# Whole ViT layer in raw Bass: patch embedding, image-masked attention, and top-2 MoE with f32r dispatch and combine, on hand-placed SBUF regions and semaphores

A Trainium2 kernel in raw Bass, reviewed for correctness before it was run.

## The reference

~~~python
import numpy as np
import jax
import jax.numpy as jnp
def _softmax(x, axis=-1):
    return jax.nn.softmax(x, axis=axis)
def _gelu(x):
    return jax.nn.gelu(x, approximate=True)
def _silu(x):
    return jax.nn.silu(x)
def _sigmoid(x):
    return jax.nn.sigmoid(x)
def _layernorm(x, axis=-1, eps=1e-05):
    m = jnp.mean(x, axis=axis, keepdims=True)
    v = jnp.var(x, axis=axis, keepdims=True)
    return (x - m) / jnp.sqrt(v + eps)
def _scatter_add(tgt, idx, src, axis=0):
    return tgt.at[idx].add(src)
def _segment_sum(src, seg, n):
    return jax.ops.segment_sum(src, seg, n)
kernel_name = 'mk_vit_tower_d1_tok_img1024_r4_765c38'
def setup_inputs(seed: int=0):
    np.random.seed(seed)
    _w = jnp.asarray
    def _rec_inputs():
        import jax
        import jax.numpy as jnp
        _rk = jax.random.key(seed)
        x = -0.00016672 + 0.999947 * jax.random.normal(jax.random.fold_in(_rk, 1), (16, 3, 96, 96), jnp.float32)
        return x
    x = _rec_inputs()
    def _L0_tok_setup():
        import jax, jax.numpy as jnp
        import numpy as np
        P = 16
        def _patchify(x):
            B, C, H, W = x.shape
            gh, gw = (H // P, W // P)
            x = x.reshape(B, C, gh, P, gw, P)
            x = x.transpose(0, 2, 4, 1, 3, 5)
            return x.reshape(B, gh * gw, C * P * P)
        key = jax.random.key(seed)
        k1, k2, k3, k4, k5 = jax.random.split(key, 5)
        B, C, S = (64, 3, 96)
        lin_in, lout = (P * P * C, 256)
        n_patches = (S // P) ** 2
        return {'x': jax.random.normal(k1, (B, C, S, S), dtype=jnp.float32), 'W': jax.random.normal(k2, (lout, lin_in), dtype=jnp.float32) * 0.02, 'b': jax.random.normal(k3, (lout,), dtype=jnp.float32) * 0.02, 'class_token': jax.random.normal(k4, (1, 1, lout), dtype=jnp.float32) * 0.02, 'pos_embedding': jax.random.normal(k5, (1, n_patches + 1, lout), dtype=jnp.float32) * 0.02}
    _L0_tok_all = _L0_tok_setup()
    _L0_tok_in = {k: v for k, v in _L0_tok_all.items() if k in ('W', 'b', 'class_token', 'pos_embedding')}
    del _L0_tok_all
    def _L0_attn_setup():
        import jax, jax.numpy as jnp
        import numpy as np
        N_HEAD = 16
        Q_DIM = 64
        V_DIM = 64
        WINDOW = 129
        DIL = 1
        key = jax.random.key(seed)
        ks = jax.random.split(key, 9)
        B, N, E = (1, 512, 256)
        s = 0.02
        return {'x': jax.random.normal(ks[0], (B, N, E), jnp.float32), 'Wq': jax.random.normal(ks[1], (E, N_HEAD * Q_DIM), jnp.float32) * s, 'bq': jax.random.normal(ks[2], (N_HEAD * Q_DIM,), jnp.float32) * s, 'Wk': jax.random.normal(ks[3], (E, N_HEAD * Q_DIM), jnp.float32) * s, 'bk': jax.random.normal(ks[4], (N_HEAD * Q_DIM,), jnp.float32) * s, 'Wv': jax.random.normal(ks[5], (E, N_HEAD * V_DIM), jnp.float32) * s, 'bv': jax.random.normal(ks[6], (N_HEAD * V_DIM,), jnp.float32) * s, 'Wo': jax.random.normal(ks[7], (N_HEAD * V_DIM, E), jnp.float32) * s, 'bo': jax.random.normal(ks[8], (E,), jnp.float32) * s}
    _L0_attn_all = _L0_attn_setup()
    _L0_attn_in = {k: v for k, v in _L0_attn_all.items() if k in ('Wq', 'bq', 'Wk', 'bk', 'Wv', 'bv', 'Wo', 'bo')}
    del _L0_attn_all
    def _L0_ffn_setup():
        import math
        import jax, jax.numpy as jnp
        import numpy as np
        D_MODEL = 256
        D_HIDDEN = 1024
        N_EXPERTS = 8
        TOP_K = 2
        CAPACITY_FACTOR = 1.25
        key = jax.random.key(seed)
        ks = jax.random.split(key, 8)
        s = 0.02
        x = jax.random.normal(ks[0], (4, 512, D_MODEL), dtype=jnp.float32)
        router_w = jax.random.normal(ks[1], (D_MODEL, N_EXPERTS), dtype=jnp.float32) * s
        router_b = jnp.zeros((N_EXPERTS,), dtype=jnp.float32)
        w1 = jax.random.normal(ks[2], (N_EXPERTS, D_MODEL, D_HIDDEN), dtype=jnp.float32) * s
        b1 = jnp.zeros((N_EXPERTS, D_HIDDEN), dtype=jnp.float32)
        w2 = jax.random.normal(ks[3], (N_EXPERTS, D_HIDDEN, D_MODEL), dtype=jnp.float32) * s
        b2 = jnp.zeros((N_EXPERTS, D_MODEL), dtype=jnp.float32)
        return {'x': x, 'router_w': router_w, 'router_b': router_b, 'w1': w1, 'b1': b1, 'w2': w2, 'b2': b2}
    _L0_ffn_all = _L0_ffn_setup()
    _L0_ffn_in = {k: v for k, v in _L0_ffn_all.items() if k in ('router_w', 'router_b', 'w1', 'b1', 'w2', 'b2')}
    del _L0_ffn_all
    return {'x': x, 'L0_tok_W': _L0_tok_in['W'], 'L0_tok_b': _L0_tok_in['b'], 'L0_tok_class_token': _L0_tok_in['class_token'], 'L0_tok_pos_embedding': _L0_tok_in['pos_embedding'], 'L0_attn_Wq': _L0_attn_in['Wq'], 'L0_attn_bq': _L0_attn_in['bq'], 'L0_attn_Wk': _L0_attn_in['Wk'], 'L0_attn_bk': _L0_attn_in['bk'], 'L0_attn_Wv': _L0_attn_in['Wv'], 'L0_attn_bv': _L0_attn_in['bv'], 'L0_attn_Wo': _L0_attn_in['Wo'], 'L0_attn_bo': _L0_attn_in['bo'], 'L0_ffn_router_w': _L0_ffn_in['router_w'], 'L0_ffn_router_b': _L0_ffn_in['router_b'], 'L0_ffn_w1': _L0_ffn_in['w1'], 'L0_ffn_b1': _L0_ffn_in['b1'], 'L0_ffn_w2': _L0_ffn_in['w2'], 'L0_ffn_b2': _L0_ffn_in['b2']}
def reference(x, L0_tok_W, L0_tok_b, L0_tok_class_token, L0_tok_pos_embedding, L0_attn_Wq, L0_attn_bq, L0_attn_Wk, L0_attn_bk, L0_attn_Wv, L0_attn_bv, L0_attn_Wo, L0_attn_bo, L0_ffn_router_w, L0_ffn_router_b, L0_ffn_w1, L0_ffn_b1, L0_ffn_w2, L0_ffn_b2):
    import jax
    import jax.numpy as jnp
    def _L0_tok_ref(x, W, b, class_token, pos_embedding):
        import jax, jax.numpy as jnp
        import numpy as np
        P = 16
        def _patchify(x):
            B, C, H, W = x.shape
            gh, gw = (H // P, W // P)
            x = x.reshape(B, C, gh, P, gw, P)
            x = x.transpose(0, 2, 4, 1, 3, 5)
            return x.reshape(B, gh * gw, C * P * P)
        patches = _patchify(x)
        proj = jnp.einsum('bnk,dk->bnd', patches, W) + b
        B = x.shape[0]
        cls = jnp.broadcast_to(class_token, (B, 1, proj.shape[-1]))
        out = jnp.concatenate([cls, proj], axis=1) + pos_embedding
        return out
    def _L0_attn_ref(x, Wq, bq, Wk, bk, Wv, bv, Wo, bo):
        import jax, jax.numpy as jnp
        import numpy as np
        N_HEAD = 16
        Q_DIM = 64
        V_DIM = 64
        WINDOW = 129
        DIL = 1
        B, N, E = x.shape
        Q = (x @ Wq + bq).reshape(B, N, N_HEAD, Q_DIM).transpose(0, 2, 1, 3)
        K = (x @ Wk + bk).reshape(B, N, N_HEAD, Q_DIM).transpose(0, 2, 1, 3)
        V = (x @ Wv + bv).reshape(B, N, N_HEAD, V_DIM).transpose(0, 2, 1, 3)
        scores = jnp.einsum('bhid,bhjd->bhij', Q, K)
        idx = jnp.arange(N)
        diff = idx[None, :] - idx[:, None]
        half = WINDOW // 2
        band = (jnp.abs(diff) <= half * DIL) & (diff % DIL == 0)
        columns = jnp.where(band[None, None], scores, jnp.float32(0.0))
        attn = jax.nn.softmax(columns, axis=-1)
        out = attn @ V
        out = out.transpose(0, 2, 1, 3).reshape(B, N, N_HEAD * V_DIM)
        return out @ Wo + bo
    def _L0_ffn_ref(x, router_w, router_b, w1, b1, w2, b2):
        import math
        import jax, jax.numpy as jnp
        import numpy as np
        D_MODEL = 256
        D_HIDDEN = 1024
        N_EXPERTS = 8
        TOP_K = 2
        CAPACITY_FACTOR = 1.25
        B, T, D = x.shape
        N = B * T
        E = N_EXPERTS
        capacity = max(1, math.ceil(N / E * CAPACITY_FACTOR))
        x_flat = x.reshape(N, D)
        logits = x_flat.astype(jnp.float32) @ router_w + router_b
        gates = jax.nn.softmax(logits, axis=-1)
        _, topk_idx = jax.lax.top_k(gates, TOP_K)
        expert_mask = jax.nn.one_hot(topk_idx, E, dtype=jnp.int32).sum(1)
        pos = jnp.cumsum(expert_mask, axis=0) - 1
        expert_mask = expert_mask * (pos < capacity)
        valid = expert_mask > 0
        pos_c = jnp.where(valid, pos, capacity)
        e_idx = jnp.broadcast_to(jnp.arange(E), (N, E))
        dispatched = x_flat[:, None, :] * valid[:, :, None].astype(x.dtype)
        buf = jnp.zeros((E, capacity + 1, D), x.dtype).at[e_idx.ravel(), pos_c.ravel()].add(dispatched.reshape(N * E, D))
        buf = buf[:, :capacity]
        h = jax.nn.gelu(jnp.einsum('ecd,edh->ech', buf, w1) + b1[:, None, :], approximate=False)
        out = jnp.einsum('ech,ehd->ecd', h, w2) + b2[:, None, :]
        pos_g = jnp.minimum(pos_c, capacity - 1)
        gathered = out[e_idx, pos_g]
        weights = (gates * valid).astype(x.dtype)
        y = jnp.einsum('ned,ne->nd', gathered, weights)
        return y.reshape(B, T, D)
    h = _L0_tok_ref(x, L0_tok_W, L0_tok_b, L0_tok_class_token, L0_tok_pos_embedding)
    h = h + _L0_attn_ref(_layernorm(h, axis=-1), L0_attn_Wq, L0_attn_bq, L0_attn_Wk, L0_attn_bk, L0_attn_Wv, L0_attn_bv, L0_attn_Wo, L0_attn_bo)
    h = h + _L0_ffn_ref(_layernorm(h, axis=-1), L0_ffn_router_w, L0_ffn_router_b, L0_ffn_w1, L0_ffn_b1, L0_ffn_w2, L0_ffn_b2)
    return h
_drawn_inputs = setup_inputs
def setup_inputs(seed=0):
    import zlib
    import numpy as np
    out = dict(_drawn_inputs(seed))
    spreads = {'L0_ffn_router_b': (0.0, 0.285), 'L0_ffn_b1': (0.0, 0.584), 'L0_ffn_b2': (0.0, 0.1)}
    factors = {'L0_tok_class_token': 3.407, 'L0_attn_bq': 8.0, 'L0_attn_bk': 8.0}
    for name, (base, spread) in spreads.items():
        noise = np.random.default_rng([zlib.crc32(name.encode()), seed]).standard_normal(out[name].shape)
        drawn = base * np.exp(spread * noise) if base else spread * noise
        out[name] = jnp.asarray(drawn.astype(out[name].dtype))
    for name, factor in factors.items():
        out[name] = (out[name] * factor).astype(out[name].dtype)
    return out
~~~

## The kernel

A first version; none has passed the check yet.

The kernel runs the whole layer for 592 tokens on one core. All five engines are programmed directly, and one semaphore serves each producer–consumer edge. Attention packs three 37-token images into each 111-wide block and separates them with a bf16 mask matmul. The MoE builds one-hot slot matrices, then gathers and scatters tokens with f32r high/low matmul pairs. Expert weights stream into SBUF regions that earlier stages have finished with, so loads overlap compute.

~~~python
from contextlib import ExitStack
import concourse.bass as bass
from concourse import mybir
IMAGES, CHANNELS, SIDE, PATCH = 16, 3, 96, 16
GRID = SIDE // PATCH
SEQ = GRID * GRID + 1
TOKENS = IMAGES * SEQ
D = 256
DC = D // 128
PATCH_IN = CHANNELS * PATCH * PATCH
PC = PATCH_IN // 128
HEADS, HD = 16, 64
PAIRS = HEADS * HD // 128
EXPERTS, HIDDEN = 8, 1024
HC = HIDDEN // 128
CAP = -(-TOKENS * 5 // (EXPERTS * 4))
SLOTS = EXPERTS * CAP
HALF_SLOTS = SLOTS // 2
EMB_ROWS = SEQ + 2
TILES = [(s, min(128, TOKENS - s)) for s in range(0, TOKENS, 128)]
NT = len(TILES)
PER = 3
AT = [(s, min(PER * SEQ, TOKENS - s)) for s in range(0, TOKENS, PER * SEQ)]
W3 = PER * SEQ
HALF = TOKENS // 2
EPS = 1e-5
BIG = 2.0 ** 126
C_ID, C_TRI, C_ONE, C_SLOT, C_EXP, C_ML, C_MR, C_END = 0, 128, 256, 384, 480, 488, 600, 712
def build(nc, patches, wT, emb, emb_sel, consts, wq, wk, wv, bqk, bv, wo, bo, rw, rb, w1, b1, w2, b2, out):
    f32, f32r, bf16, u32 = mybir.dt.float32, mybir.dt.float32r, mybir.dt.bfloat16, mybir.dt.uint32
    ALU, ACT, AX = mybir.AluOpType, mybir.ActivationFunctionType, mybir.AxisListType
    ctx = ExitStack()
    with ctx:
        def sem(name):
            return ctx.enter_context(nc.semaphore(name))
        arena = ctx.enter_context(nc.sbuf_tensor("arena", [128, 212736 // 4], f32))
        base = nc.sbuf_base - 212736
        at = [base]
        def region(n_bytes):
            start = at[0]
            at[0] += -(-n_bytes // 32) * 32
            assert at[0] <= base + 212736
            return start
        def sb(name, shape, dt, offset=None):
            n_bytes = 2 if dt == bf16 else 4
            for n in shape[1:]:
                n_bytes *= n
            return nc.alloc_sbuf_tensor_at(name, shape, dt, offset=region(n_bytes) if offset is None else offset)
        EXPERT_BYTES = 4 * (DC * HIDDEN + HC * D)
        r_own = [region(EXPERT_BYTES), region(EXPERT_BYTES)]
        r_qkvw = region(4 * 3 * DC * 1024)
        r_patch = region(4 * (NT * PC * 128 + PC * D))
        r_v = region(4 * len(AT) * 1024)
        r_qk = region(4 * 2 * PAIRS * TOKENS)
        r_e = region(4 * 4 * 8 * W3)
        r_ot = region(4 * PAIRS * TOKENS)
        wqkv_sb = sb("wqkv_sb", [128, 3, DC, 1024], f32, r_qkvw)
        b2_sb = sb("b2_sb", [CAP, EXPERTS, D], f32, r_qkvw + EXPERT_BYTES)
        patches_sb = sb("patches_sb", [128, NT, PC, 128], f32, r_patch)
        wT_sb = sb("wT_sb", [128, PC, D], f32, r_patch + 4 * NT * PC * 128)
        v_sb = sb("v_sb", [W3, len(AT), 1024], f32, r_v)
        hidden_sb = sb("hidden_sb", [128, 2, HC, CAP], f32, r_v + EXPERT_BYTES)
        qT_sb = sb("qT_sb", [128, PAIRS, TOKENS], f32, r_qk)
        kT_sb = sb("kT_sb", [128, PAIRS, TOKENS], f32, r_qk + 4 * PAIRS * TOKENS)
        p_sb = sb("p_sb", [128, NT, EXPERTS, CAP], f32r, r_qk)
        pT_sb = sb("pT_sb", [CAP, EXPERTS, TOKENS], f32r, r_qk + 4 * PAIRS * TOKENS)
        e_sb = sb("e_sb", [W3, 2, 2, 4, W3], f32, r_e)
        eT_sb = sb("eT_sb", [W3, 2, 2, 4, W3], f32, r_e + 4 * 16 * W3)
        x_hi = sb("x_hi", [128, NT, D], f32r, r_e)
        x_lo = sb("x_lo", [128, NT, D], f32r, r_e + 4 * NT * D)
        oT_sb = sb("oT_sb", [128, PAIRS, TOKENS], f32, r_ot)
        xe_sb = sb("xe_sb", [128, DC, EXPERTS, CAP], f32, r_ot)
        y_at = r_ot + 4 * DC * SLOTS
        y_sb = sb("y_sb", [CAP, 2, D], f32, y_at)
        y_hi = sb("y_hi", [CAP, 2, D], f32r, y_at + 4 * 2 * D)
        y_lo = sb("y_lo", [CAP, 2, D], f32r, y_at + 4 * 4 * D)
        slot_at = r_own + [r_patch, r_qkvw, r_v] + r_own + [r_patch]
        w1_sb = [sb(f"w1_{e}", [128, DC, HIDDEN], f32, slot_at[e]) for e in range(EXPERTS)]
        w2_sb = [sb(f"w2_{e}", [128, HC, D], f32, slot_at[e] + 4 * DC * HIDDEN) for e in range(EXPERTS)]
        wo_sb = sb("wo_sb", [128, PAIRS, D], f32)
        bv_sb = sb("bv_sb", [W3, 1024], f32)
        bo_sb = sb("bo_sb", [128, D], f32)
        h_sb = sb("h_sb", [128, NT, D], f32)
        ln_sb = sb("ln_sb", [128, 2, D], f32)
        lnT_sb = sb("lnT_sb", [128, DC, TOKENS], f32)
        const_sb = sb("const_sb", [128, C_END], f32)
        maskL = sb("maskL", [128, W3], bf16)
        maskR = sb("maskR", [128, 4, W3], bf16)
        emb_sb = sb("emb_sb", [EMB_ROWS, D], f32)
        sel_sb = sb("sel_sb", [EMB_ROWS, TOKENS], f32)
        bqk_sb = sb("bqk_sb", [128, 2, PAIRS], f32)
        rw_sb = sb("rw_sb", [128, DC, EXPERTS], f32)
        rb_sb = sb("rb_sb", [1, EXPERTS], f32)
        b1_sb = sb("b1_sb", [128, EXPERTS, HC], f32)
        stats = sb("stats", [128, 2 * NT, 6], f32)
        mean_var = sb("mean_var", [128, 2 * NT, 2], f32)
        var_eps = sb("var_eps", [128, 2 * NT], f32)
        std = sb("std", [128, 2 * NT], f32)
        rstd = sb("rstd", [128, 2 * NT], f32)
        neg_max = sb("neg_max", [W3, 2, 2, 4], f32)
        row_sum = sb("row_sum", [W3, 2, 2, 4], f32)
        row_inv = sb("row_inv", [W3, 2, 2, 4], f32)
        logits = sb("logits", [128, NT, EXPERTS], f32)
        top8 = sb("top8", [128, NT, 8], f32)
        top_at = sb("top_at", [128, NT, 8], u32)
        top_atf = sb("top_atf", [128, NT, 2], f32)
        first = sb("first", [128, NT, EXPERTS], f32)
        chosen = sb("chosen", [128, NT, EXPERTS], f32)
        valid = sb("valid", [128, NT, EXPERTS], f32)
        slot = sb("slot", [128, NT, EXPERTS], f32)
        shifted = sb("shifted", [128, NT, EXPERTS], f32)
        gate_exp = sb("gate_exp", [128, NT, EXPERTS], f32)
        gate_sum = sb("gate_sum", [128, NT], f32)
        gate_inv = sb("gate_inv", [128, NT], f32)
        gates = sb("gates", [128, NT, EXPERTS], f32)
        slot_gate = sb("slot_gate", [CAP, EXPERTS], f32)
        bank = [ctx.enter_context(nc.psum_tensor(f"bank{i}", [128, 512], f32)) for i in range(8)]
        ident = const_sb[:, C_ID:C_ID + 128]
        before = const_sb[:, C_TRI:C_TRI + 128]
        ones = const_sb[:, C_ONE:C_ONE + 128]
        slot_no = const_sb[:, C_SLOT:C_SLOT + CAP]
        expert_no = const_sb[:, C_EXP:C_EXP + EXPERTS]
        const_in, emb_in, wT_in = sem("const_in"), sem("emb_in"), sem("wT_in")
        patches_in = [sem(f"patches_in{t}") for t in range(NT)]
        wv_in, wq_in, wk_in, bv_in, bqk_in = sem("wv_in"), sem("wq_in"), sem("wk_in"), sem("bv_in"), sem("bqk_in")
        wo_in, bo_in, router_in, b1_in, b2_in = sem("wo_in"), sem("bo_in"), sem("router_in"), sem("b1_in"), sem("b2_in")
        expert_in = [sem(f"expert_in{e}") for e in range(EXPERTS)]
        out_sent = sem("out_sent")
        patch_mm, ln_T, v_mm, qk_mm = sem("patch_mm"), sem("ln_T"), sem("v_mm"), sem("qk_mm")
        scores_mm, e_T, pv_mm, wo_mm = sem("scores_mm"), sem("e_T"), sem("pv_mm"), sem("wo_mm")
        router_mm, pos_mm, dispatch_mm, gate_mm = sem("router_mm"), sem("pos_mm"), sem("dispatch_mm"), sem("gate_mm")
        p_T, up_mm, down_mm, combine_mm, y_final = sem("p_T"), sem("up_mm"), sem("down_mm"), sem("combine_mm"), sem("y_final")
        h_ready, std_ready, lnT_ready, qk_ready = sem("h_ready"), sem("std_ready"), sem("lnT_ready"), sem("qk_ready")
        exp_ready, oT_ready, pT_ready, gate_exp_ready = sem("exp_ready"), sem("oT_ready"), sem("pT_ready"), sem("gate_exp_ready")
        xe0_ready, gelu_ready = sem("xe0_ready"), sem("gelu_ready")
        mask_ready, stats_ready, mv_ready, var_ready = sem("mask_ready"), sem("stats_ready"), sem("mv_ready"), sem("var_ready")
        rstd_ready, ln_ready, v_ready, max_ready = sem("rstd_ready"), sem("ln_ready"), sem("v_ready"), sem("max_ready")
        inv_ready, eT_ready, h2_ready = sem("inv_ready"), sem("eT_ready"), sem("h2_ready")
        x_hi_ready, x_lo_ready, zero_ready, logits_ready = sem("x_hi_ready"), sem("x_lo_ready"), sem("zero_ready"), sem("logits_ready")
        top_ready, top_at_ready, atf_ready, first_ready = sem("top_ready"), sem("top_at_ready"), sem("atf_ready"), sem("first_ready")
        chosen_ready, valid_ready, slot_ready, p_ready = sem("chosen_ready"), sem("valid_ready"), sem("slot_ready"), sem("p_ready")
        shifted_ready, gate_sum_ready, gate_inv_ready = sem("shifted_ready"), sem("gate_sum_ready"), sem("gate_inv_ready")
        gates_ready, xe1_ready, slot_gate_ready = sem("gates_ready"), sem("xe1_ready"), sem("slot_gate_ready")
        y_biased, y_hi_ready, y_ready, out_ready = sem("y_biased"), sem("y_hi_ready"), sem("y_ready"), sem("out_ready")
        hb_ready, norm_ready = sem("hb_ready"), sem("norm_ready")
        V_BANKS, QK_BANKS = [0, 1, 2], [3, 4, 7]
        GROUPS = [(o, a) for o in range(2) for a in range(len(AT))]
        NG = len(GROUPS)
        def score_bank(g, b):
            return bank[2 * (g % 2) + b]
        def out_bank(g):
            return bank[6 + g % 2]
        def lnT_bank(t):
            return bank[5 + t % 2]
        XE_BANKS = [[0, 1], [2, 7]]
        UP_BANKS = [4, 7]
        GATE_BANK = 3
        LOGIT_COLS, POS_COLS = slice(256, 256 + EXPERTS), slice(264, 264 + EXPERTS)
        block = ctx.enter_context(nc.Block())
        @block.sync
        def _(sp):
            sp.dma_start(const_sb[:, :], consts).then_inc(const_in, 16)
            sp.dma_start(patches_sb[:, 0, :, :], patches[:, 0, :, :]).then_inc(patches_in[0], 16)
            sp.dma_start(wT_sb[:, :, :], wT).then_inc(wT_in, 16)
            for t in range(1, NT):
                sp.dma_start(patches_sb[:, t, :, :], patches[:, t, :, :]).then_inc(patches_in[t], 16)
            for i, (w, s) in enumerate(((wv, wv_in), (wq, wq_in), (wk, wk_in))):
                i = (2, 0, 1)[i]
                sp.dma_start(wqkv_sb[:, i, :, :], w.rearrange("(c p) n -> p c n", p=128)).then_inc(s, 16)
            sp.dma_start(wo_sb[:, :, :], wo.rearrange("(c p) n -> p c n", p=128)).then_inc(wo_in, 16)
            def load_expert(e):
                sp.dma_start(w1_sb[e][:, :, :], w1[e].rearrange("(c p) n -> p c n", p=128)).then_inc(expert_in[e], 16)
                sp.dma_start(w2_sb[e][:, :, :], w2[e].rearrange("(c p) n -> p c n", p=128)).then_inc(expert_in[e], 16)
            load_expert(0)
            load_expert(1)
            sp.wait_ge(patch_mm, NT)
            load_expert(2)
            sp.wait_ge(v_mm, 2 * len(AT))
            sp.wait_ge(qk_mm, 4 * PAIRS)
            load_expert(3)
            sp.dma_start(b2_sb[:, :, :], b2.unsqueeze(0).to_broadcast([CAP, EXPERTS, D])).then_inc(b2_in, 16)
            sp.wait_ge(pv_mm, NG)
            load_expert(4)
            for e, used in ((5, 0), (6, 1), (7, 2)):
                sp.wait_ge(down_mm, used + 1)
                load_expert(e)
            for t, (s, n) in enumerate(TILES):
                sp.wait_ge(out_ready, t + 1)
                sp.dma_start(out[s:s + n, :], h_sb[0:n, t, :]).then_inc(out_sent, 16)
            sp.wait_ge(out_sent, 16 * NT)
        @block.gpsimd
        def _(pool):
            pool.dma_start(emb_sb[:, :], emb).then_inc(emb_in, 16)
            pool.dma_start(sel_sb[:, :], emb_sel).then_inc(emb_in, 16)
            pool.dma_start(bv_sb[:, :], bv.unsqueeze(0).to_broadcast([W3, 1024])).then_inc(bv_in, 16)
            pool.dma_start(bqk_sb[:, :, :], bqk).then_inc(bqk_in, 16)
            pool.dma_start(bo_sb[:, :], bo.unsqueeze(0).to_broadcast([128, D])).then_inc(bo_in, 16)
            pool.dma_start(rw_sb[:, :, :], rw.rearrange("(c p) n -> p c n", p=128)).then_inc(router_in, 16)
            pool.dma_start(rb_sb[:, :], rb.unsqueeze(0)).then_inc(router_in, 16)
            pool.dma_start(b1_sb[:, :, :], b1).then_inc(b1_in, 16)
            pool.wait_ge(bo_in, 16)
            for t, (s, n) in enumerate(TILES):
                pool.wait_ge(ln_ready, t + 1)
                pool.tensor_tensor(h_sb[0:n, t, :], h_sb[0:n, t, :], bo_sb[0:n, :], ALU.add).then_inc(hb_ready, 1)
            for g, (o, a) in enumerate(GROUPS):
                n = AT[a][1]
                for b in range(2):
                    pool.wait_ge(inv_ready, 2 * g + b + 1)
                    e = e_sb[0:n, g % 2, b, :, 0:n]
                    pool.tensor_tensor(e, e, row_inv[0:n, g % 2, b, :].unsqueeze(2).to_broadcast([n, 4, n]),
                                       ALU.mult).then_inc(norm_ready, 1)
        @block.scalar
        def _(act):
            def std_of(i, n):
                act.wait_ge(var_ready, i + 1)
                act.activation(std[0:n, i:i + 1], var_eps[0:n, i:i + 1], ACT.Sqrt).then_inc(std_ready, 1)
            def copy_lnT(i, t):
                s, n = TILES[t]
                act.wait_ge(ln_T, i + 1)
                act.activation(lnT_sb[:, :, s:s + n],
                               lnT_bank(t)[:, 0:D].rearrange("p (c n) -> p c n", c=DC)[:, :, 0:n],
                               ACT.Copy).then_inc(lnT_ready, 1)
            for t, (s, n) in enumerate(TILES):
                act.wait_ge(patch_mm, t + 1)
                act.activation(h_sb[0:n, t, :], bank[t][0:n, 0:D], ACT.Copy).then_inc(h_ready, 1)
                std_of(t, n)
                if t >= 1:
                    copy_lnT(t - 1, t - 1)
            copy_lnT(NT - 1, NT - 1)
            act.wait_ge(bqk_in, 16)
            for u in range(4 * PAIRS):
                pair, which, half = u // 4, u // 2 % 2, u % 2
                act.wait_ge(qk_mm, u + 1)
                dst = (qT_sb, kT_sb)[which]
                act.activation(dst[:, pair, half * HALF:(half + 1) * HALF], bank[QK_BANKS[u % 3]][:, 0:HALF],
                               ACT.Identity, bias=bqk_sb[:, which, pair:pair + 1]).then_inc(qk_ready, 1)
            def exps(g):
                n = AT[GROUPS[g][1]][1]
                if g >= 2:
                    act.wait_ge(e_T, 2 * (g - 1))
                for b in range(2):
                    act.wait_ge(max_ready, 2 * g + b + 1)
                    for j in range(4):
                        act.activation(e_sb[0:n, g % 2, b, j, 0:n], score_bank(g, b)[0:n, j * W3:j * W3 + n], ACT.Exp,
                                       bias=neg_max[0:n, g % 2, b, j:j + 1],
                                       accum_out=row_sum[0:n, g % 2, b, j:j + 1]).then_inc(exp_ready, 1)
            def copy_oT(g):
                o, a = GROUPS[g]
                s, n = AT[a]
                act.wait_ge(pv_mm, g + 1)
                act.activation(oT_sb[:, 4 * o:4 * o + 4, s:s + n],
                               out_bank(g)[:, 0:4 * W3].rearrange("p (j n) -> p j n", j=4)[:, :, 0:n],
                               ACT.Copy).then_inc(oT_ready, 1)
            for step in range(NG + 2):
                if step < NG:
                    exps(step)
                if step >= 2:
                    copy_oT(step - 2)
            for t, (s, n) in enumerate(TILES):
                std_of(NT + t, n)
                copy_lnT(NT + t, t)
            act.wait_ge(shifted_ready, 1)
            act.activation(gate_exp[:, :, :], shifted[:, :, :], ACT.Exp).then_inc(gate_exp_ready, 1)
            def copy_pT(t):
                s, n = TILES[t]
                for q in range(2):
                    act.wait_ge(p_T, 2 * t + q + 1)
                    act.activation(pT_sb[:, 4 * q:4 * q + 4, s:s + n],
                                   bank[5 + q][0:CAP, :].rearrange("p (e n) -> p e n", e=4)[:, :, 0:n],
                                   ACT.Copy).then_inc(pT_ready, 1)
            for t in range(NT - 1):
                copy_pT(t)
            act.wait_ge(dispatch_mm, NT)
            for half in range(2):
                act.activation(xe_sb[:, 0, 4 * half:4 * half + 4, :],
                               bank[XE_BANKS[0][half]][:, 0:HALF_SLOTS].rearrange("p (e c) -> p e c", e=4),
                               ACT.Copy).then_inc(xe0_ready, 1)
            copy_pT(NT - 1)
            act.wait_ge(b1_in, 16)
            for e in range(EXPERTS):
                if e >= 2:
                    act.wait_ge(down_mm, e - 1)
                for q in range(2):
                    act.wait_ge(up_mm, 2 * e + q + 1)
                    for k in range(4):
                        c = 4 * q + k
                        act.activation(hidden_sb[:, e % 2, c, :], bank[UP_BANKS[q]][:, k * CAP:(k + 1) * CAP],
                                       ACT.Gelu, bias=b1_sb[:, e, c:c + 1]).then_inc(gelu_ready, 1)
        @block.vector
        def _(dve):
            dve.wait_ge(const_in, 16)
            for j in range(4):
                dve.tensor_copy(maskR[:, j, :], const_sb[:, C_MR:C_MR + W3]).then_inc(mask_ready, 1)
            dve.tensor_copy(maskL[:, :], const_sb[:, C_ML:C_ML + W3]).then_inc(mask_ready, 1)
            dve.memset(logits[:, :, :], 0.0).then_inc(zero_ready, 1)
            dve.memset(top8[:, :, :], 0.0).then_inc(zero_ready, 1)
            def moments(i, t):
                n = TILES[t][1]
                dve.bn_stats(stats[0:n, i, :], h_sb[0:n, t, :]).then_inc(stats_ready, 1)
                dve.wait_ge(stats_ready, i + 1)
                dve.bn_aggr(mean_var[0:n, i, :], stats[0:n, i, :]).then_inc(mv_ready, 1)
                dve.wait_ge(mv_ready, i + 1)
                dve.tensor_scalar(var_eps[0:n, i:i + 1], mean_var[0:n, i, 1:2], EPS, None, ALU.add).then_inc(var_ready, 1)
            def normalise(i, t):
                n = TILES[t][1]
                dve.wait_ge(std_ready, i + 1)
                dve.reciprocal(rstd[0:n, i:i + 1], std[0:n, i:i + 1]).then_inc(rstd_ready, 1)
                dve.wait_ge(rstd_ready, i + 1)
                if i >= 2:
                    dve.wait_ge(ln_T, i - 1)
                if i >= NT + 2:
                    dve.wait_ge(x_lo_ready, i - NT - 1)
                dve.tensor_scalar(ln_sb[0:n, i % 2, :], h_sb[0:n, t, :], mean_var[0:n, i, 0:1],
                                  rstd[0:n, i:i + 1], ALU.subtract, ALU.mult).then_inc(ln_ready, 1)
            for t in range(NT):
                dve.wait_ge(h_ready, t + 1)
                moments(t, t)
                normalise(t, t)
            dve.wait_ge(bv_in, 16)
            for u in range(2 * len(AT)):
                a, half = u // 2, u % 2
                n = AT[a][1]
                dve.wait_ge(v_mm, u + 1)
                dve.tensor_tensor(v_sb[0:n, a, half * 512:(half + 1) * 512], bank[V_BANKS[u % 3]][0:n, :],
                                  bv_sb[0:n, half * 512:(half + 1) * 512], ALU.add).then_inc(v_ready, 1)
            def row_max(g):
                n = AT[GROUPS[g][1]][1]
                for b in range(2):
                    dve.wait_ge(scores_mm, 2 * g + b + 1)
                    if g >= 2:
                        dve.wait_ge(exp_ready, 8 * (g - 2) + 4 * (b + 1))
                    dve.tensor_reduce(neg_max[0:n, g % 2, b, :],
                                      score_bank(g, b)[0:n, 0:4 * W3].rearrange("p (j n) -> p j n", j=4)[:, :, 0:n],
                                      AX.X, ALU.max, negate=True).then_inc(max_ready, 1)
            def copy_eT(g):
                n = AT[GROUPS[g][1]][1]
                if g >= 2:
                    dve.wait_ge(pv_mm, g - 1)
                for b in range(2):
                    dve.wait_ge(e_T, 2 * g + b + 1)
                    dve.tensor_copy(eT_sb[0:n, g % 2, b, :, 0:n],
                                    bank[4 + b][0:n, 0:4 * W3].rearrange("p (j n) -> p j n", j=4)[:, :, 0:n])\
                       .then_inc(eT_ready, 1)
            def inverse_sums(g):
                n = AT[GROUPS[g][1]][1]
                for b in range(2):
                    dve.wait_ge(exp_ready, 8 * g + 4 * (b + 1))
                    if g >= 2:
                        dve.wait_ge(norm_ready, 2 * (g - 2) + b + 1)
                    dve.reciprocal(row_inv[0:n, g % 2, b, :], row_sum[0:n, g % 2, b, :]).then_inc(inv_ready, 1)
            for step in range(NG + 1):
                if step < NG:
                    row_max(step)
                if step >= 1:
                    copy_eT(step - 1)
                if step < NG:
                    inverse_sums(step)
            def residual(t):
                s, n = TILES[t]
                dve.wait_ge(wo_mm, t + 1)
                dve.wait_ge(hb_ready, t + 1)
                dve.tensor_tensor(h_sb[0:n, t, :], h_sb[0:n, t, :], bank[t][0:n, 0:D], ALU.add).then_inc(h2_ready, 1)
                dve.wait_ge(h2_ready, t + 1)
                moments(NT + t, t)
            def split_x(t):
                n = TILES[t][1]
                x = ln_sb[0:n, (NT + t) % 2, :]
                dve.wait_ge(ln_ready, NT + t + 1)
                dve.tensor_copy(x_hi[0:n, t, :], x).then_inc(x_hi_ready, 1)
                dve.wait_ge(x_hi_ready, t + 1)
                dve.tensor_tensor(x_lo[0:n, t, :], x, x_hi[0:n, t, :].bitcast(f32), ALU.subtract).then_inc(x_lo_ready, 1)
            def choose(t):
                n = TILES[t][1]
                dve.wait_ge(router_mm, t + 1)
                dve.wait_ge(zero_ready, 2)
                dve.tensor_copy(logits[0:n, t, :], bank[t][0:n, LOGIT_COLS]).then_inc(logits_ready, 1)
                dve.wait_ge(logits_ready, t + 1)
                dve.max(top8[0:n, t, :], logits[0:n, t, :]).then_inc(top_ready, 1)
                dve.wait_ge(top_ready, t + 1)
                dve.max_index(top_at[0:n, t, :], top8[0:n, t, :], logits[0:n, t, :]).then_inc(top_at_ready, 1)
                dve.wait_ge(top_at_ready, t + 1)
                dve.tensor_copy(top_atf[0:n, t, :], top_at[0:n, t, 0:2]).then_inc(atf_ready, 1)
                dve.wait_ge(atf_ready, t + 1)
                dve.tensor_scalar(first[0:n, t, :], expert_no[0:n, :], top_atf[0:n, t, 0:1], None,
                                  ALU.is_equal).then_inc(first_ready, 1)
                dve.wait_ge(first_ready, t + 1)
                dve.scalar_tensor_tensor(chosen[0:n, t, :], expert_no[0:n, :], top_atf[0:n, t, 1:2],
                                         first[0:n, t, :], ALU.is_equal, ALU.add).then_inc(chosen_ready, 1)
            def place(t):
                n = TILES[t][1]
                pos = bank[t][0:n, POS_COLS]
                dve.wait_ge(pos_mm, t + 1)
                dve.wait_ge(chosen_ready, t + 1)
                dve.scalar_tensor_tensor(valid[0:n, t, :], pos, float(CAP), chosen[0:n, t, :],
                                         ALU.is_lt, ALU.mult).then_inc(valid_ready, 1)
                dve.wait_ge(valid_ready, t + 1)
                dve.scalar_tensor_tensor(slot[0:n, t, :], pos, 1.0, valid[0:n, t, :],
                                         ALU.add, ALU.mult).then_inc(slot_ready, 1)
                dve.wait_ge(slot_ready, t + 1)
                dve.tensor_tensor(p_sb[0:n, t, :, :], slot_no[0:n, :].unsqueeze(1).to_broadcast([n, EXPERTS, CAP]),
                                  slot[0:n, t, :].unsqueeze(2).to_broadcast([n, EXPERTS, CAP]),
                                  ALU.is_equal).then_inc(p_ready, 1)
            residual(0)
            normalise(NT, 0)
            for t in range(1, NT):
                split_x(t - 1)
                residual(t)
                normalise(NT + t, t)
                choose(t - 1)
                if t >= 2:
                    place(t - 2)
            split_x(NT - 1)
            choose(NT - 1)
            place(NT - 2)
            place(NT - 1)
            dve.wait_ge(logits_ready, NT)
            dve.wait_ge(top_ready, NT)
            dve.tensor_tensor(shifted[:, :, :], logits[:, :, :], top8[:, :, 0:1].to_broadcast([128, NT, EXPERTS]),
                              ALU.subtract).then_inc(shifted_ready, 1)
            dve.wait_ge(gate_exp_ready, 1)
            dve.tensor_reduce(gate_sum[:, :], gate_exp[:, :, :], AX.X, ALU.add).then_inc(gate_sum_ready, 1)
            dve.wait_ge(gate_sum_ready, 1)
            dve.reciprocal(gate_inv[:, :], gate_sum[:, :]).then_inc(gate_inv_ready, 1)
            dve.wait_ge(gate_inv_ready, 1)
            dve.tensor_tensor(gates[:, :, :], gate_exp[:, :, :],
                              gate_inv[:, :].unsqueeze(2).to_broadcast([128, NT, EXPERTS]), ALU.mult).then_inc(gates_ready, 1)
            dve.wait_ge(dispatch_mm, NT)
            for half in range(2):
                dve.tensor_copy(xe_sb[:, 1, 4 * half:4 * half + 4, :],
                                bank[XE_BANKS[1][half]][:, 0:HALF_SLOTS].rearrange("p (e c) -> p e c", e=4))\
                   .then_inc(xe1_ready, 1)
            dve.wait_ge(gate_mm, 1)
            dve.tensor_copy(slot_gate[:, :], bank[GATE_BANK][0:CAP, 0:EXPERTS]).then_inc(slot_gate_ready, 1)
            dve.wait_ge(slot_gate_ready, 1)
            dve.wait_ge(b2_in, 16)
            for e in range(EXPERTS):
                dve.wait_ge(down_mm, e + 1)
                if e >= 2:
                    dve.wait_ge(y_ready, e - 1)
                dve.tensor_tensor(y_sb[:, e % 2, :], bank[5 + e % 2][0:CAP, 0:D], b2_sb[:, e, :],
                                  ALU.add).then_inc(y_biased, 1)
                dve.wait_ge(y_biased, e + 1)
                if e >= 2:
                    dve.wait_ge(combine_mm, e - 1)
                dve.tensor_scalar(y_hi[:, e % 2, :], y_sb[:, e % 2, :], slot_gate[:, e:e + 1], None,
                                  ALU.mult).then_inc(y_hi_ready, 1)
                dve.wait_ge(y_hi_ready, e + 1)
                dve.scalar_tensor_tensor(y_lo[:, e % 2, :], y_sb[:, e % 2, :], slot_gate[:, e:e + 1],
                                         y_hi[:, e % 2, :].bitcast(f32), ALU.mult, ALU.subtract).then_inc(y_ready, 1)
            for t, (s, n) in enumerate(TILES):
                dve.wait_ge(y_final, t // 2 + 1)
                dve.tensor_tensor(h_sb[0:n, t, :], h_sb[0:n, t, :], bank[t // 2][0:n, (t % 2) * D:(t % 2 + 1) * D],
                                  ALU.add).then_inc(out_ready, 1)
        @block.tensor
        def _(pe):
            mm = pe.matmul
            def embed(t):
                s, n = TILES[t]
                pe.wait_ge(patches_in[t], 16)
                for c in range(PC):
                    mm(bank[t][0:n, 0:D], patches_sb[:, t, c, 0:n], wT_sb[:, c, :], start=c == 0, stop=False)
                mm(bank[t][0:n, 0:D], sel_sb[:, s:s + n], emb_sb[:, :], start=False, stop=True).then_inc(patch_mm, 1)
            def transpose_ln(i, t):
                n = TILES[t][1]
                pe.wait_ge(ln_ready, i + 1)
                if t >= 2:
                    pe.wait_ge(lnT_ready, i - 1)
                for c in range(DC):
                    last = pe.transpose(lnT_bank(t)[:, c * 128:c * 128 + n], ln_sb[0:n, i % 2, c * 128:(c + 1) * 128],
                                        ident[0:n, 0:n])
                last.then_inc(ln_T, 1)
            def project_v(a):
                s, n = AT[a]
                pe.wait_ge(lnT_ready, (s + n - 1) // 128 + 1)
                for half in range(2):
                    u = 2 * a + half
                    if u >= 3:
                        pe.wait_ge(v_ready, u - 2)
                    for c in range(DC):
                        last = mm(bank[V_BANKS[u % 3]][0:n, :], lnT_sb[:, c, s:s + n],
                                  wqkv_sb[:, 2, c, half * 512:(half + 1) * 512], start=c == 0, stop=c == DC - 1)
                    last.then_inc(v_mm, 1)
            pe.wait_ge(const_in, 16)
            pe.wait_ge(wT_in, 16)
            pe.wait_ge(emb_in, 32)
            embed(0)
            for t in range(1, NT):
                embed(t)
                transpose_ln(t - 1, t - 1)
            pe.wait_ge(wv_in, 16)
            pe.wait_ge(h_ready, NT)
            project_v(0)
            project_v(1)
            transpose_ln(NT - 1, NT - 1)
            for a in range(2, len(AT)):
                project_v(a)
            pe.wait_ge(wq_in, 16)
            pe.wait_ge(wk_in, 16)
            for u in range(4 * PAIRS):
                pair, which, half = u // 4, u // 2 % 2, u % 2
                if u >= 3:
                    pe.wait_ge(qk_ready, u - 2)
                for c in range(DC):
                    last = mm(bank[QK_BANKS[u % 3]][:, 0:HALF], wqkv_sb[:, which, c, pair * 128:(pair + 1) * 128],
                              lnT_sb[:, c, half * HALF:(half + 1) * HALF], start=c == 0, stop=c == DC - 1)
                last.then_inc(qk_mm, 1)
            def scores(g):
                o, a = GROUPS[g]
                s, n = AT[a]
                for b in range(2):
                    if g >= 2:
                        pe.wait_ge(exp_ready, 8 * (g - 2) + 4 * (b + 1))
                    rows = slice(64 * b, 64 * b + 64)
                    masked = n > SEQ
                    if masked:
                        mm(score_bank(g, b)[0:n, 0:4 * W3], maskL[rows, :], maskR[rows, :, :].rearrange("p j n -> p (j n)"),
                           start=True, stop=False)
                    for j in range(4):
                        last = mm(score_bank(g, b)[0:n, j * W3:j * W3 + n], qT_sb[rows, 4 * o + j, s:s + n],
                                  kT_sb[rows, 4 * o + j, s:s + n], start=not masked, stop=j == 3 or not masked)
                    last.then_inc(scores_mm, 1)
            def transpose_e(g):
                n = AT[GROUPS[g][1]][1]
                for b in range(2):
                    pe.wait_ge(norm_ready, 2 * g + b + 1)
                    if g >= 1:
                        pe.wait_ge(eT_ready, 2 * (g - 1) + b + 1)
                    for j in range(4):
                        last = pe.transpose(bank[4 + b][0:n, j * W3:j * W3 + n], e_sb[0:n, g % 2, b, j, 0:n],
                                            ident[0:n, 0:n])
                    last.then_inc(e_T, 1)
            def weigh_v(g):
                o, a = GROUPS[g]
                n = AT[a][1]
                pe.wait_ge(eT_ready, 2 * g + 2)
                if g >= 2:
                    pe.wait_ge(oT_ready, g - 1)
                for j in range(4):
                    for b in range(2):
                        head = 2 * (4 * o + j) + b
                        last = mm(out_bank(g)[64 * b:64 * b + 64, j * W3:j * W3 + n],
                                  v_sb[0:n, a, head * HD:(head + 1) * HD], eT_sb[0:n, g % 2, b, j, 0:n],
                                  start=True, stop=True)
                last.then_inc(pv_mm, 1)
            def project_out(t):
                s, n = TILES[t]
                pe.wait_ge(oT_ready, len(AT) + (s + n - 1) // W3 + 1)
                pe.wait_ge(exp_ready, 8 * (NG - 2) if t == 0 else 8 * NG)
                if t == 4:
                    pe.wait_ge(eT_ready, 2 * NG)
                for c in range(PAIRS):
                    last = mm(bank[t][0:n, 0:D], oT_sb[:, c, s:s + n], wo_sb[:, c, :], start=c == 0, stop=c == PAIRS - 1)
                last.then_inc(wo_mm, 1)
            def route(t):
                s, n = TILES[t]
                pe.wait_ge(lnT_ready, NT + t + 1)
                for c in range(DC):
                    mm(bank[t][0:n, LOGIT_COLS], lnT_sb[:, c, s:s + n], rw_sb[:, c, :], start=c == 0, stop=False)
                mm(bank[t][0:n, LOGIT_COLS], ones[0:1, 0:n], rb_sb[:, :], start=False, stop=True).then_inc(router_mm, 1)
            def count(t):
                n = TILES[t][1]
                pe.wait_ge(chosen_ready, t + 1)
                for u in range(t):
                    mm(bank[t][0:n, POS_COLS], ones[:, 0:n], chosen[:, u, :], start=u == 0, stop=False)
                mm(bank[t][0:n, POS_COLS], before[0:n, 0:n], chosen[0:n, t, :], start=t == 0, stop=True).then_inc(pos_mm, 1)
            def dispatch(t):
                n = TILES[t][1]
                pe.wait_ge(p_ready, t + 1)
                pe.wait_ge(x_lo_ready, t + 1)
                for c in range(DC):
                    for half in range(2):
                        for part in (x_hi, x_lo):
                            last = mm(bank[XE_BANKS[c][half]][:, 0:HALF_SLOTS], part[0:n, t, c * 128:(c + 1) * 128],
                                      p_sb[0:n, t, 4 * half:4 * half + 4, :].rearrange("p e c -> p (e c)"),
                                      start=t == 0 and part is x_hi, stop=t == NT - 1 and part is x_lo)
                last.then_inc(dispatch_mm, 1)
            def transpose_p(t):
                n = TILES[t][1]
                for q in range(2):
                    if t >= 1:
                        pe.wait_ge(pT_ready, 2 * (t - 1) + q + 1)
                    for k in range(4):
                        last = pe.transpose(bank[5 + q][0:CAP, k * 128:k * 128 + n],
                                            p_sb[0:n, t, 4 * q + k, :].bitcast(f32), ident[0:n, 0:n])
                    last.then_inc(p_T, 1)
            for step in range(NG + 1):
                if step == 0:
                    pe.wait_ge(mask_ready, 5)
                    pe.wait_ge(v_ready, 2 * len(AT))
                    pe.wait_ge(qk_ready, 4 * PAIRS)
                if step < NG:
                    scores(step)
                if step >= 1:
                    transpose_e(step - 1)
                if step >= 2:
                    weigh_v(step - 2)
            project_out(0)
            weigh_v(NG - 1)
            project_out(1)
            pe.wait_ge(oT_ready, NG)
            pe.wait_ge(router_in, 32)
            transpose_ln(NT, 0)
            project_out(2)
            route(0)
            transpose_ln(NT + 1, 1)
            project_out(3)
            count(0)
            route(1)
            transpose_ln(NT + 2, 2)
            project_out(4)
            count(1)
            route(2)
            transpose_ln(NT + 3, 3)
            count(2)
            pe.wait_ge(p_ready, 1)
            route(3)
            transpose_ln(NT + 4, 4)
            pe.wait_ge(p_ready, 3)
            dispatch(0)
            route(4)
            count(3)
            dispatch(1)
            dispatch(2)
            count(4)
            pe.wait_ge(lnT_ready, 2 * NT)
            transpose_p(0)
            transpose_p(1)
            transpose_p(2)
            dispatch(3)
            transpose_p(3)
            dispatch(4)
            pe.wait_ge(gates_ready, 1)
            for e in range(EXPERTS):
                for t, (s, n) in enumerate(TILES):
                    last = mm(bank[GATE_BANK][0:CAP, e:e + 1], p_sb[0:n, t, e, :].bitcast(f32), gates[0:n, t, e:e + 1],
                              start=t == 0, stop=t == NT - 1)
            last.then_inc(gate_mm, 1)
            transpose_p(4)
            def up(e):
                pe.wait_ge(expert_in[e], 32)
                if e % 4 == 0:
                    pe.wait_ge(xe0_ready, e // 4 + 1)
                    pe.wait_ge(xe1_ready, 2)
                for q in range(2):
                    if e >= 1:
                        pe.wait_ge(gelu_ready, 8 * (e - 1) + 4 * (q + 1))
                    for k in range(4):
                        hc = 4 * q + k
                        for c in range(DC):
                            last = mm(bank[UP_BANKS[q]][:, k * CAP:(k + 1) * CAP], w1_sb[e][:, c, hc * 128:(hc + 1) * 128],
                                      xe_sb[:, c, e, :], start=c == 0, stop=c == DC - 1)
                    last.then_inc(up_mm, 1)
            def down(e):
                if e == 0:
                    pe.wait_ge(pT_ready, 2 * NT)
                if e >= 2:
                    pe.wait_ge(y_biased, e - 1)
                for c in range(HC):
                    pe.wait_ge(gelu_ready, 8 * e + c + 1)
                    last = mm(bank[5 + e % 2][0:CAP, 0:D], hidden_sb[:, e % 2, c, :], w2_sb[e][:, c, :],
                              start=c == 0, stop=c == HC - 1)
                last.then_inc(down_mm, 1)
            def combine(e):
                pe.wait_ge(y_ready, e + 1)
                if e == 0:
                    pe.wait_ge(xe0_ready, 2)
                for t, (s, n) in enumerate(TILES):
                    for part in (y_hi, y_lo):
                        last = mm(bank[t // 2][0:n, (t % 2) * D:(t % 2 + 1) * D], pT_sb[:, e, s:s + n], part[:, e % 2, :],
                                  start=e == 0 and part is y_hi and t % 2 == 0,
                                  stop=e == EXPERTS - 1 and part is y_lo and (t % 2 == 1 or t == NT - 1),
                                  skip_group_check=True)
                    if e == EXPERTS - 1 and (t % 2 == 1 or t == NT - 1):
                        last.then_inc(y_final, 1)
                if e < EXPERTS - 1:
                    last.then_inc(combine_mm, 1)
            up(0)
            up(1)
            down(0)
            for e in range(1, EXPERTS):
                if e + 1 < EXPERTS:
                    up(e + 1)
                down(e)
                combine(e - 1)
            combine(EXPERTS - 1)
def constants():
    import numpy as np
    c = np.zeros((128, C_END), np.float32)
    c[:, C_ID:C_ID + 128] = np.eye(128)
    c[:, C_TRI:C_TRI + 128] = np.triu(np.ones((128, 128)), 1)
    c[:, C_ONE:C_ONE + 128] = 1.0
    c[:, C_SLOT:C_SLOT + CAP] = np.arange(1, CAP + 1)
    c[:, C_EXP:C_EXP + EXPERTS] = np.arange(EXPERTS)
    for i in range(PER):
        mine = slice(i * SEQ, (i + 1) * SEQ)
        for row in (i, 64 + i):
            c[row, C_ML:C_ML + W3][mine] = 1.0
            c[row, C_MR:C_MR + W3] = -BIG
            c[row, C_MR:C_MR + W3][mine] = 0.0
    sel = np.zeros((EMB_ROWS, IMAGES, SEQ), np.float32)
    for i in range(SEQ):
        sel[i, :, i] = 1.0
        sel[SEQ if i else SEQ + 1, :, i] = 1.0
    return c, sel.reshape(EMB_ROWS, TOKENS)
def kernel(x, L0_tok_W, L0_tok_b, L0_tok_class_token, L0_tok_pos_embedding, L0_attn_Wq, L0_attn_bq, L0_attn_Wk,
           L0_attn_bk, L0_attn_Wv, L0_attn_bv, L0_attn_Wo, L0_attn_bo, L0_ffn_router_w, L0_ffn_router_b, L0_ffn_w1,
           L0_ffn_b1, L0_ffn_w2, L0_ffn_b2):
    import numpy as np
    import concourse.bacc as bacc
    from concourse.bass_utils import run_bass_kernel_spmd
    p = np.asarray(x).reshape(IMAGES, CHANNELS, GRID, PATCH, GRID, PATCH).transpose(1, 3, 5, 0, 2, 4)
    cols = np.zeros((PATCH_IN, IMAGES, SEQ), np.float32)
    cols[:, :, 1:] = p.reshape(PATCH_IN, IMAGES, GRID * GRID)
    padded = np.zeros((PATCH_IN, NT * 128), np.float32)
    padded[:, :TOKENS] = cols.reshape(PATCH_IN, TOKENS)
    consts, sel = constants()
    arrays = {
        "patches": padded.reshape(PC, 128, NT, 128).transpose(1, 2, 0, 3),
        "wT": np.asarray(L0_tok_W).T.reshape(PC, 128, D).transpose(1, 0, 2),
        "emb": np.concatenate([np.asarray(L0_tok_pos_embedding)[0], np.asarray(L0_tok_b)[None],
                               np.asarray(L0_tok_class_token)[0]]),
        "emb_sel": sel, "consts": consts,
        "wq": L0_attn_Wq, "wk": L0_attn_Wk, "wv": L0_attn_Wv,
        "bqk": np.stack([np.asarray(L0_attn_bq), np.asarray(L0_attn_bk)]).reshape(2, PAIRS, 128).transpose(2, 0, 1),
        "bv": L0_attn_bv, "wo": L0_attn_Wo, "bo": L0_attn_bo, "rw": L0_ffn_router_w, "rb": L0_ffn_router_b,
        "w1": L0_ffn_w1, "b1": np.asarray(L0_ffn_b1).reshape(EXPERTS, HC, 128).transpose(2, 0, 1),
        "w2": L0_ffn_w2, "b2": L0_ffn_b2,
    }
    arrays = {k: np.ascontiguousarray(v) for k, v in arrays.items()}
    nc = bacc.Bacc("TRN2", target_bir_lowering=False, num_devices=1)
    args = [nc.dram_tensor(k, a.shape, mybir.dt.from_np(a.dtype), kind="ExternalInput").ap() for k, a in arrays.items()]
    out = nc.dram_tensor("out", (TOKENS, D), mybir.dt.float32, kind="ExternalOutput").ap()
    build(nc, *args, out)
    r = run_bass_kernel_spmd(nc, [arrays], core_ids=[0])
    return r.results[0]["out"].reshape(IMAGES, SEQ, D)
~~~

## The check

The check is the build for the chip, then a run in the instruction-level simulator with its race detector on. The run must end, and the outputs must be finite and agree with the reference within bounds. The ways it can end:

A. it passes
B. a data race: two accesses to the same memory (SBUF, PSUM or DRAM) that nothing orders, a PSUM bank conflict among them
C. a semaphore race: a wait that different increments can meet, or an increment or clear that is not ordered with a wait and can change what the wait sees
D. deadlock or hang: instructions wait on each other for ever, whether the build finds the cycle, the simulator stops, or the run times out
E. NaN or inf turns up in an output or on the way
F. wrong values: finite, but they differ from the reference by more than the check allows
G. a read of memory that was never written or still holds another tile's data, or an access out of bounds
H. the build refuses the kernel: no space, an operand or instruction that the hardware rules do not allow, or a check of the builder such as low-precision accumulation
I. the chip stops the program with an error

## The review, before the run

**SBUF space and overlays.** The regions end near 209,952 of 212,736 bytes, so everything fits.
- `x_lo` spans r_e+5120..10240 and overlaps `eT_sb` slot 0. That slot was last read by `weigh_v(10)`, which precedes `project_out(0)` on PE, and DVE waits for `wo_mm`. Slot 1 starts at r_e+10656, so the late `weigh_v(11)` is not touched.
- `p_sb`/`pT_sb` over q/k, `xe_sb`/`y_*` over `oT_sb`, and `hidden_sb` over `v_sb` are all ordered through PE semaphores.
- Expert reloads wait for `patch_mm`, `v_mm`/`qk_mm`, `pv_mm`, or `down_mm` at `used + 1`. All are correct.

**PSUM banks.**
- Score banks 0–3 are reused after `exp_ready` 8(g-2)+4(b+1), and ACT reads only after `max_ready`.
- `project_out(0)` waits only for `exp_ready` 80, while group 10 last used bank 0. `transpose_e(11)` has already waited for `norm_ready`, which follows every exp, so this is safe.
- `count(t)` writes the bank that `choose(t)` reads, but only after `chosen_ready`.
- `dispatch(0)` takes banks 0–2 after `p_ready` 3, so `place(0..2)` is finished with them.
- Bank 7 passes from dispatch to `up` after `xe1_ready` 2. Combine takes banks 0–2 after `xe0_ready` 2 and the earlier `xe1_ready` wait.
- The combine accumulation starts only on the even tile of each bank. The odd tile finds clear bits and overwrites, which follows the Trainium skill's PSUM page on groups sharing a bank.

**Same-engine hazards.** Each DVE read after write has its own wait (`stats_ready`, `mv_ready`, `rstd_ready`, `x_hi_ready`, `slot_ready`, `y_biased` and others). `ln_sb` reuse is covered by `ln_T` and `x_lo_ready`.

**Deadlock.** The attention steps and the routing order of PE, DVE, ACT and Pool were walked trip by trip. ACT blocks on `shifted_ready` before `copy_pT`, but PE issues `count(4)` before `transpose_p(0)`, so DVE reaches `shifted`. No cycle was found.

**Values.** With 37 tokens the ±64 band keeps every score. CAP is 93, as in the reference. `before` is strictly upper triangular, giving exclusive counts. The mask stays finite at -2^126, and its exp is zero. The f32r moving operands have 372 and 256 columns. Gelu is the erf form. `logits` and `top8` are zeroed, so the 48 spare rows of tile 4 are defined.

**DMA completions against consumers.** Each input semaphore was paired with its wait:
- PE waits for `const_in`, `wT_in`, `emb_in` 32, `patches_in[t]`, `wv_in`, `wq_in`, `wk_in`, `router_in` 32 and `expert_in[e]` 32.
- ACT waits for `bqk_in` and `b1_in`.
- DVE waits for `const_in`, `bv_in` and `b2_in`.
- Pool waits for `bo_in`.
- `wo_in` has no waiter on any engine.

The load is `sp.dma_start(wo_sb[:, :, :], ...).then_inc(wo_in, 16)`. The reader is `project_out`, with `oT_sb[:, c, s:s + n], wo_sb[:, c, :]`. Its only waits are `oT_ready`, `exp_ready` and, for t == 4, `eT_ready`, and none of these descends from the `wo` transfer.

Waiting for `wk_in` does not help, because that DMA was issued earlier. The `expert_in[0]` DMAs were issued later but are waited for only in `up(0)`, after all projections. They would prove nothing in any case: the Trainium skill's DMA page says that DMAs on one queue do not complete in order, and that only the full semaphore count shows the data has landed.

In simulated time the weights almost certainly arrive long before attention ends, so the numbers would look right. The race detector asks for an ordering edge between the DMA write of `wo_sb` and the PE read, and there is none. This is the least trustworthy place. The missing line is `pe.wait_ge(wo_in, 16)` before `project_out(0)`.

Chances: A 4%, B 85%, C 2%, D 1%, E 1%, F 2%, G 1%, H 4%, I 0%.

Forecast: B

## The result

The version failed with a data race.

~~~text
RaceCondition: Single-core race (core 0)
READ(wo_sb_84) without proper synchronization with prior op WRITE(wo_sb_84) that updates wo_in to 16, but this READ only waited on wo_in >= 0. The prior op is SDMA packets on HWDGE queue of SP (qSPDynamicHW) engines 0,1,2,3,4,5,6,7,8,9,10,11,12,13,14,15 (#10 on engine 0).
Prior Instruction I-134 :  SP DMACopy out=[dt.float32@wo_sb_84_set:[[2048, 128], [256, 8], [1, 256]]] in=[dt.float32@wo_set:[[256, 128], [32768, 8], [1, 256]]] queue=qSPDynamicHW mode=Copy oob_is_err=True cce_op=AluOpType.bypass single_packet=False ant_dge_precooked=True  update:S[wo_in]+=16
Current Instruction I-1773 :  PE Matmult wait:S[exp_ready]>=80 out=[dt.float32@bank0_set:[[512, 128], [1, 256]]] in=[dt.float32@wo_sb_84_set:[[2048, 128], [1, 256]], dt.float32@oT_sb_63_set:[[4736, 128], [1, 128]]] start_tensor_calc=True stop_tensor_calc=False tile_size=(128, 128) tile_position=(0, 0) 
~~~

## The repair

A later version passed the same check. Against the failing version:

~~~diff
--- before.py
+++ after.py
@@ -594,6 +594,7 @@
                     transpose_e(step - 1)
                 if step >= 2:
                     weigh_v(step - 2)
+            pe.wait_ge(wo_in, 16)
             project_out(0)
             weigh_v(NG - 1)
             project_out(1)
~~~

## Why

The fault is a load whose completion semaphore has no waiter. SP issues

`sp.dma_start(wo_sb[:, :, :], wo.rearrange("(c p) n -> p c n", p=128)).then_inc(wo_in, 16)`

and the string `wo_in` otherwise appears only where the semaphore is created. The only reader of `wo_sb` is `project_out` on PE:

`last = mm(bank[t][0:n, 0:D], oT_sb[:, c, s:s + n], wo_sb[:, c, :], ...)`

The message identifies the trip. Its output is `bank0` with 256 columns, its operands are `wo_sb` and 128 columns of `oT_sb`, and it has `start_tensor_calc=True` and `stop_tensor_calc=False`. That is `project_out(0)` at `c == 0`, because only `t == 0` writes `bank[0]` while reading `wo_sb`.

The printed wait, `exp_ready>=80`, fits. `AT` has six blocks, since 592 tokens in steps of 111 give five full blocks and one of 37. So `NG` is 12, and `8 * (NG - 2)` is 80.

The other wait in that call is `oT_ready` at 6 + 127 // 111 + 1 = 8. It shows that ACT has copied eight attention outputs. It says nothing about `wo`.

Nor does an earlier PE wait carry the edge. Before `project_out(0)`, PE waits on `const_in`, `wT_in`, `emb_in`, `patches_in`, `wv_in`, `wq_in` and `wk_in`, and on semaphores from compute engines. The four engines other than SP wait at that stage only for transfers of other tensors.

SP issues every DMA in that PE list, other than the GpSimd `emb_in` pair, before the `wo` transfer. Their completion cannot show that a later transfer has landed. SP's program order does not help either, because issuing a DMA is not finishing it. PE's first wait on a later SP load is `expert_in` in `up(0)`, which comes after all projections. The checker therefore states that the read "only waited on wo_in >= 0".

The repair adds `pe.wait_ge(wo_in, 16)` directly before `project_out(0)`. One DMA increments `wo_in`, by 16, so the value 16 means the whole transfer is complete. PE's matmuls run in program order, so the same wait covers `project_out(1)` to `project_out(4)`.

`wo_sb` has a region of its own and is written once, so no later write needs ordering against these reads. The new wait cannot close a cycle, because SP issues the `wo` load before its first wait, `sp.wait_ge(patch_mm, NT)`.

This cures the fault and does not merely silence the check: it adds the missing edge between the write and the read. It is the only line in the diff, and the version with it passed. The remaining synchronisation, layout and numerics of the failing version therefore need no change for this check.

The evidence does not show when the `wo` data arrived relative to the read. It also does not show whether any number was wrong in the failing run, since the message reports ordering only.

## On a chip

The missing wait is real on a chip too: nothing would hold the matmul back if the `wo` transfer were late, and it would then multiply by whatever bytes `wo_sb` held, with no error expected. This rests on the code and on the Trainium skill's page "DMA: Bandwidth & Descriptors", which makes the full completion count the sign that data has landed. The load is issued long before its use, so actual harm may be rare; that is not run.

## The review in hindsight

The review was right, in both letter and line. The deciding step was pairing every input semaphore with a waiter on each engine, which left "`wo_in` has no waiter on any engine". It then checked the reader's own waits and found that none descends from the transfer. The line it proposed, at the place it proposed, is the repair.

One supporting remark goes too far. Of the later `expert_in[0]` loads it says "They would prove nothing in any case". The DMA page it cites says that a semaphore increment lands only after every earlier write from that same SDMA engine. Its counterexample is a later transfer that uses fewer engines. By its rule for splitting a transfer, the `wo` and expert loads, each with 128 partitions outermost, would all use sixteen engines, so a full count on the later one could say something about the earlier. The sign that page tells authors to rely on is still a transfer's own full count.

Whether the race detector would credit that is not run. The conclusion does not depend on it, because PE waits for `expert_in` only in `up`, after every `project_out`.

## What to carry to other kernels

In a hand-synchronised kernel, list every DMA completion semaphore and find the `wait_ge` on the engine that reads the destination, or a chain of waits that leads from it. A semaphore that is incremented and never waited on marks a place to look for a missing edge. Without a wait or an explicit drain that shows the data has landed, a transfer issued early is still unordered with its reader, however much work lies between them: the race detector judges by such ordering, and so should a reader of the code.
